# Adjacency-building phase rebuilt around bucket pairs: bf16 one-hots made four chunks at a time, four buffers spread over two tensors, new semaphore counts on the vector, scalar and tensor engines

A Trainium2 kernel in raw Bass, reviewed for correctness before it was run.

## The reference

~~~python
import numpy as np
import jax
import jax.numpy as jnp
def _softmax(x, axis=-1):
    return jax.nn.softmax(x, axis=axis)
def _gelu(x):
    return jax.nn.gelu(x, approximate=True)
def _silu(x):
    return jax.nn.silu(x)
def _sigmoid(x):
    return jax.nn.sigmoid(x)
def _layernorm(x, axis=-1, eps=1e-05):
    m = jnp.mean(x, axis=axis, keepdims=True)
    v = jnp.var(x, axis=axis, keepdims=True)
    return (x - m) / jnp.sqrt(v + eps)
def _scatter_add(tgt, idx, src, axis=0):
    return tgt.at[idx].add(src)
def _segment_sum(src, seg, n):
    return jax.ops.segment_sum(src, seg, n)
kernel_name = 'mk_gnn_preln_d4_gnn_r8_c2b613'
def setup_inputs(seed: int=0):
    np.random.seed(seed)
    _w = jnp.asarray
    def _rec_inputs():
        import jax
        import jax.numpy as jnp
        _gk = jax.random.key(seed)
        x = -8.776e-05 + 1 * jax.random.normal(jax.random.fold_in(_gk, 1), (1250, 512), jnp.float32)
        src = jax.random.randint(jax.random.fold_in(_gk, 2), (20000,), 0, 1250, jnp.int32)
        dst = jax.random.randint(jax.random.fold_in(_gk, 3), (20000,), 0, 1250, jnp.int32)
        _o = jnp.argsort(dst, stable=True)
        src = src[_o]
        dst = dst[_o]
        edge_type_2 = jax.random.randint(jax.random.fold_in(_gk, 14), (20000,), 0, 2, jnp.int32)
        edge_weight = jax.random.uniform(jax.random.fold_in(_gk, 15), (20000,), jnp.float32, 0.0, 0.0999999)
        node_vec = jax.random.uniform(jax.random.fold_in(_gk, 16), (1250,), jnp.float32, 0.0, 0.999988)
        return (x, src, dst, edge_type_2, edge_weight, node_vec)
    x, src, dst, edge_type_2, edge_weight, node_vec = _rec_inputs()
    def _L0_gnn_setup():
        import jax, jax.numpy as jnp
        import numpy as np
        NUM_RELATIONS = 2
        NUM_BASES = 30
        HIDDEN = 512
        N_NODES = 1250
        N_EDGES = 20000
        def rgcn_gate_layer(x, row, col, edge_type, basis, att, gate_w, root, bias):
            H = x.shape[1]
            w = jnp.einsum('rb,bio->rio', att, basis)
            x_j = x[col]
            msgs = []
            for r in range(NUM_RELATIONS):
                gate = jax.nn.sigmoid(x_j @ gate_w[r, :, 0])
                msgs.append(gate[:, None] * x_j @ w[r])
            msg = jnp.where((edge_type == 0)[:, None], msgs[0], msgs[1])
            agg = jax.ops.segment_sum(msg, row, num_segments=x.shape[0])
            return agg + x @ root + bias
        key = jax.random.key(seed)
        ks = jax.random.split(key, 16)
        H, R, B = (HIDDEN, NUM_RELATIONS, NUM_BASES)
        bound = 1.0 / np.sqrt(B * H)
        u = lambda k, shape: jax.random.uniform(k, shape, jnp.float32, -bound, bound)
        inp = {'x': jax.random.normal(ks[0], (N_NODES, H), jnp.float32), 'edge_index': jax.random.randint(ks[1], (2, N_EDGES), 0, N_NODES, jnp.int32), 'edge_type': jax.random.randint(ks[2], (N_EDGES,), 0, R, jnp.int32), 'basis1': u(ks[3], (B, H, H)), 'att1': u(ks[4], (R, B)), 'gate_w1': u(ks[5], (R, H, 1)), 'root1': u(ks[6], (H, H)), 'bias1': u(ks[7], (H,)), 'basis2': u(ks[8], (B, H, H)), 'att2': u(ks[9], (R, B)), 'gate_w2': u(ks[10], (R, H, 1)), 'root2': u(ks[11], (H, H)), 'bias2': u(ks[12], (H,))}
        return inp
    _L0_gnn_all = _L0_gnn_setup()
    _L0_gnn_in = {k: v for k, v in _L0_gnn_all.items() if k in ('basis1', 'att1', 'gate_w1', 'root1', 'bias1', 'basis2', 'att2', 'gate_w2', 'root2', 'bias2')}
    del _L0_gnn_all
    def _L1_gnn_setup():
        import jax, jax.numpy as jnp
        import numpy as np
        N_NODES = 6250
        N_EDGES = 50000
        DIM = 512
        def _graph_conv(x, W0, W1, b, diag, edge_vals, edge_src, edge_dst):
            n = x.shape[0]
            self_term = diag[:, None] * (x @ W0)
            msgs = edge_vals[:, None] * (x @ W1)[edge_src]
            neigh = jax.ops.segment_sum(msgs, edge_dst, num_segments=n)
            return jax.nn.relu(self_term + neigh + b)
        key = jax.random.key(seed)
        ks = jax.random.split(key, 10)
        scale = 1.0 / np.sqrt(DIM)
        return {'x': jax.random.normal(ks[0], (N_NODES, DIM), jnp.float32), 'W0_1': jax.random.normal(ks[1], (DIM, DIM), jnp.float32) * scale, 'W1_1': jax.random.normal(ks[2], (DIM, DIM), jnp.float32) * scale, 'b1': jnp.zeros((DIM,), jnp.float32), 'W0_2': jax.random.normal(ks[3], (DIM, DIM), jnp.float32) * scale, 'W1_2': jax.random.normal(ks[4], (DIM, DIM), jnp.float32) * scale, 'b2': jnp.zeros((DIM,), jnp.float32), 'diag': jax.random.uniform(ks[5], (N_NODES,), jnp.float32), 'edge_vals': jax.random.uniform(ks[6], (N_EDGES,), jnp.float32) * 0.1, 'edge_src': jax.random.randint(ks[7], (N_EDGES,), 0, N_NODES, jnp.int32), 'edge_dst': jax.random.randint(ks[8], (N_EDGES,), 0, N_NODES, jnp.int32)}
    _L1_gnn_all = _L1_gnn_setup()
    _L1_gnn_in = {k: v for k, v in _L1_gnn_all.items() if k in ('W0_1', 'W1_1', 'b1', 'W0_2', 'W1_2', 'b2')}
    del _L1_gnn_all
    def _L2_gnn_setup():
        import jax, jax.numpy as jnp
        import numpy as np
        N_NODES = 2500
        N_EDGES = 40000
        D = 512
        L = 3
        key = jax.random.key(seed)
        ks = jax.random.split(key, 6)
        x = jax.random.normal(ks[0], (N_NODES, D), dtype=jnp.float32)
        Ws_self = jax.random.normal(ks[1], (L, D, D), dtype=jnp.float32) * 0.05
        Ws_neigh = jax.random.normal(ks[2], (L, D, D), dtype=jnp.float32) * 0.05
        bs = jax.random.normal(ks[3], (L, D), dtype=jnp.float32) * 0.05
        src = jax.random.randint(ks[4], (N_EDGES,), 0, N_NODES, dtype=jnp.int64)
        dst = jax.random.randint(ks[5], (N_EDGES,), 0, N_NODES, dtype=jnp.int64)
        return {'x': x, 'Ws_self': Ws_self, 'Ws_neigh': Ws_neigh, 'bs': bs, 'src': src, 'dst': dst}
    _L2_gnn_all = _L2_gnn_setup()
    _L2_gnn_in = {k: v for k, v in _L2_gnn_all.items() if k in ('Ws_self', 'Ws_neigh', 'bs')}
    del _L2_gnn_all
    def _L3_gnn_setup():
        import jax, jax.numpy as jnp
        import numpy as np
        N_NODES = 2500
        N_EDGES = 25000
        IN_DIM = 512
        LATENT = 128
        HEADS = 4
        key = jax.random.key(seed)
        k1, k2, k3, k4 = jax.random.split(key, 4)
        x = jax.random.normal(k1, (N_NODES, IN_DIM), dtype=jnp.float32)
        edges = jax.random.randint(k2, (N_EDGES, 2), 0, N_NODES, dtype=jnp.int32)
        W = jax.random.uniform(k3, (HEADS, IN_DIM, LATENT), dtype=jnp.float32)
        a = jax.random.uniform(k4, (HEADS, 2 * LATENT), dtype=jnp.float32)
        return {'x': x, 'edges': edges, 'W': W, 'a': a}
    _L3_gnn_all = _L3_gnn_setup()
    _L3_gnn_in = {k: v for k, v in _L3_gnn_all.items() if k in ('W', 'a')}
    del _L3_gnn_all
    return {'x': x, 'src': src, 'dst': dst, 'edge_type_2': edge_type_2, 'edge_weight': edge_weight, 'node_vec': node_vec, 'L0_gnn_basis1': _L0_gnn_in['basis1'], 'L0_gnn_att1': _L0_gnn_in['att1'], 'L0_gnn_gate_w1': _L0_gnn_in['gate_w1'], 'L0_gnn_root1': _L0_gnn_in['root1'], 'L0_gnn_bias1': _L0_gnn_in['bias1'], 'L0_gnn_basis2': _L0_gnn_in['basis2'], 'L0_gnn_att2': _L0_gnn_in['att2'], 'L0_gnn_gate_w2': _L0_gnn_in['gate_w2'], 'L0_gnn_root2': _L0_gnn_in['root2'], 'L0_gnn_bias2': _L0_gnn_in['bias2'], 'L1_gnn_W0_1': _L1_gnn_in['W0_1'], 'L1_gnn_W1_1': _L1_gnn_in['W1_1'], 'L1_gnn_b1': _L1_gnn_in['b1'], 'L1_gnn_W0_2': _L1_gnn_in['W0_2'], 'L1_gnn_W1_2': _L1_gnn_in['W1_2'], 'L1_gnn_b2': _L1_gnn_in['b2'], 'L2_gnn_Ws_self': _L2_gnn_in['Ws_self'], 'L2_gnn_Ws_neigh': _L2_gnn_in['Ws_neigh'], 'L2_gnn_bs': _L2_gnn_in['bs'], 'L3_gnn_W': _L3_gnn_in['W'], 'L3_gnn_a': _L3_gnn_in['a']}
def reference(x, src, dst, edge_type_2, edge_weight, node_vec, L0_gnn_basis1, L0_gnn_att1, L0_gnn_gate_w1, L0_gnn_root1, L0_gnn_bias1, L0_gnn_basis2, L0_gnn_att2, L0_gnn_gate_w2, L0_gnn_root2, L0_gnn_bias2, L1_gnn_W0_1, L1_gnn_W1_1, L1_gnn_b1, L1_gnn_W0_2, L1_gnn_W1_2, L1_gnn_b2, L2_gnn_Ws_self, L2_gnn_Ws_neigh, L2_gnn_bs, L3_gnn_W, L3_gnn_a):
    import jax
    import jax.numpy as jnp
    def _L0_gnn_ref(x, edge_index, edge_type, basis1, att1, gate_w1, root1, bias1, basis2, att2, gate_w2, root2, bias2):
        import jax, jax.numpy as jnp
        import numpy as np
        NUM_RELATIONS = 2
        NUM_BASES = 30
        HIDDEN = 512
        N_NODES = 1250
        N_EDGES = 20000
        def rgcn_gate_layer(x, row, col, edge_type, basis, att, gate_w, root, bias):
            H = x.shape[1]
            w = jnp.einsum('rb,bio->rio', att, basis)
            x_j = x[col]
            msgs = []
            for r in range(NUM_RELATIONS):
                gate = jax.nn.sigmoid(x_j @ gate_w[r, :, 0])
                msgs.append(gate[:, None] * x_j @ w[r])
            msg = jnp.where((edge_type == 0)[:, None], msgs[0], msgs[1])
            agg = jax.ops.segment_sum(msg, row, num_segments=x.shape[0])
            return agg + x @ root + bias
        row, col = (edge_index[0], edge_index[1])
        h = jax.nn.relu(rgcn_gate_layer(x, row, col, edge_type, basis1, att1, gate_w1, root1, bias1))
        out = rgcn_gate_layer(h, row, col, edge_type, basis2, att2, gate_w2, root2, bias2)
        return out
    def _L1_gnn_ref(x, W0_1, W1_1, b1, W0_2, W1_2, b2, diag, edge_vals, edge_src, edge_dst):
        import jax, jax.numpy as jnp
        import numpy as np
        N_NODES = 6250
        N_EDGES = 50000
        DIM = 512
        def _graph_conv(x, W0, W1, b, diag, edge_vals, edge_src, edge_dst):
            n = x.shape[0]
            self_term = diag[:, None] * (x @ W0)
            msgs = edge_vals[:, None] * (x @ W1)[edge_src]
            neigh = jax.ops.segment_sum(msgs, edge_dst, num_segments=n)
            return jax.nn.relu(self_term + neigh + b)
        h = _graph_conv(x, W0_1, W1_1, b1, diag, edge_vals, edge_src, edge_dst)
        h = _graph_conv(h, W0_2, W1_2, b2, diag, edge_vals, edge_src, edge_dst)
        return (h + x) * 0.5
    def _L2_gnn_ref(x, Ws_self, Ws_neigh, bs, src, dst):
        import jax, jax.numpy as jnp
        import numpy as np
        N_NODES = 2500
        N_EDGES = 40000
        D = 512
        L = 3
        n = x.shape[0]
        deg = jax.ops.segment_sum(jnp.ones_like(dst, dtype=x.dtype), dst, num_segments=n)
        inv_deg = (1.0 / jnp.clip(deg, 1.0))[:, None]
        h = x
        n_layers = Ws_self.shape[0]
        for l in range(n_layers):
            neigh = jax.ops.segment_sum(h[src], dst, num_segments=n) * inv_deg
            h = h @ Ws_self[l] + neigh @ Ws_neigh[l] + bs[l]
            if l != n_layers - 1:
                h = jax.nn.relu(h)
        return h
    def _L3_gnn_ref(x, edges, W, a):
        import jax, jax.numpy as jnp
        import numpy as np
        N_NODES = 2500
        N_EDGES = 25000
        IN_DIM = 512
        LATENT = 128
        HEADS = 4
        num_heads, _, latent_dim = W.shape
        n_nodes = x.shape[0]
        h = jnp.einsum('hif,ni->hnf', W, x)
        src = edges[:, 0]
        dst = edges[:, 1]
        h_src = h[:, src]
        h_dst = h[:, dst]
        a_src, a_dst = (a[:, :latent_dim], a[:, latent_dim:])
        logits = jnp.einsum('hl,hel->he', a_src, h_src) + jnp.einsum('hl,hel->he', a_dst, h_dst)
        logits = jax.nn.leaky_relu(logits, negative_slope=0.2)
        lw = logits.T
        seg_max = jax.ops.segment_max(lw, src, num_segments=n_nodes)
        ex = jnp.exp(lw - seg_max[src])
        denom = jax.ops.segment_sum(ex, src, num_segments=n_nodes)
        attn = ex / denom[src]
        msg = attn[:, :, None] * jnp.transpose(h_dst, (1, 0, 2))
        agg = jax.ops.segment_sum(msg, src, num_segments=n_nodes)
        return agg.reshape(n_nodes, num_heads * latent_dim)
    edge_index = jnp.stack([src, dst])
    edge_index_t = jnp.stack([src, dst], axis=1)
    h = jnp.maximum(_layernorm(x, axis=-1), 0.0)
    x = x + _L0_gnn_ref(h, edge_index, edge_type_2, L0_gnn_basis1, L0_gnn_att1, L0_gnn_gate_w1, L0_gnn_root1, L0_gnn_bias1, L0_gnn_basis2, L0_gnn_att2, L0_gnn_gate_w2, L0_gnn_root2, L0_gnn_bias2)
    h = jnp.maximum(_layernorm(x, axis=-1), 0.0)
    x = x + _L1_gnn_ref(h, L1_gnn_W0_1, L1_gnn_W1_1, L1_gnn_b1, L1_gnn_W0_2, L1_gnn_W1_2, L1_gnn_b2, node_vec, edge_weight, src, dst)
    h = jnp.maximum(_layernorm(x, axis=-1), 0.0)
    x = x + _L2_gnn_ref(h, L2_gnn_Ws_self, L2_gnn_Ws_neigh, L2_gnn_bs, src, dst)
    h = jnp.maximum(_layernorm(x, axis=-1), 0.0)
    x = x + _L3_gnn_ref(h, edge_index_t, L3_gnn_W, L3_gnn_a)
    return x
_drawn_inputs = setup_inputs
def setup_inputs(seed=0):
    import zlib
    import numpy as np
    out = dict(_drawn_inputs(seed))
    spreads = {'L1_gnn_b1': (0.0, 2.0), 'L1_gnn_b2': (0.0, 2.0)}
    factors = {'edge_weight': 8.0,
     'node_vec': 6.218,
     'L0_gnn_basis1': 8.0,
     'L0_gnn_att1': 8.0,
     'L0_gnn_gate_w1': 8.0,
     'L0_gnn_root1': 8.0,
     'L0_gnn_bias1': 22.508,
     'L0_gnn_basis2': 8.0,
     'L0_gnn_att2': 8.0,
     'L0_gnn_gate_w2': 36.078,
     'L0_gnn_root2': 8.0,
     'L0_gnn_bias2': 22.011,
     'L1_gnn_W0_1': 4.626,
     'L1_gnn_W1_1': 4.925,
     'L1_gnn_W0_2': 4.228,
     'L1_gnn_W1_2': 4.06,
     'L2_gnn_bs': 35.272,
     'L3_gnn_a': 200.0,
     'L2_gnn_Ws_self': 7.787,
     'L2_gnn_Ws_neigh': 7.493,
     'L3_gnn_W': 8.0}
    for name, (base, spread) in spreads.items():
        noise = np.random.default_rng([zlib.crc32(name.encode()), seed]).standard_normal(out[name].shape)
        drawn = base * np.exp(spread * noise) if base else spread * noise
        out[name] = jnp.asarray(drawn.astype(out[name].dtype))
    for name, factor in factors.items():
        out[name] = (out[name] * factor).astype(out[name].dtype)
    return out
~~~

## The kernel before

This version passed the check below.

Parts that the change does not touch are left out, as marked.

~~~python
from contextlib import ExitStack
import numpy as np
import concourse.bass as bass
from concourse import mybir
F32 = mybir.dt.float32
BF16 = mybir.dt.bfloat16
I32 = mybir.dt.int32
ALU = mybir.AluOpType
ACT = mybir.ActivationFunctionType
AX = mybir.AxisListType
NODES, H, EDGES, HEADS, LAT = 1250, 512, 20000, 4, 128
P = 125
NT = NODES // P
KT = H // 128
EC = EDGES // P
BUCKETS = NT * NT
CAP = 256
SLOTS = BUCKETS * CAP
CHUNKS = SLOTS // 128
BASES = 30
LN_EPS = 1e-5
NEG = -3.0e38
SLOPE = 0.2
RGCN0, RGCN1, CONV0, CONV1, SAGE0, SAGE1, SAGE2, GAT = range(8)
LAYERS = [RGCN0, RGCN1, CONV0, CONV1, SAGE0, SAGE1, SAGE2]
# ... lines 26 to 33 left out
def vec_groups(l):
    return 0 if l == GAT else 1
def build(nc, a, out):
    ctx = ExitStack()
    with ctx:
        def sb(name, shape, dt=F32):
            return ctx.enter_context(nc.sbuf_tensor(name, shape, dt))
        def sem(name):
            return ctx.enter_context(nc.semaphore(name))
        def scratch(name, shape, dt):
            return nc.dram_tensor(name, shape, dt, kind="Internal").ap()
# ... lines 45 to 56 left out
        selfs = big[:, 12500:].rearrange("p (t f) -> p t f", t=NT)
        running = big[0:P, 0:BUCKETS * EC].rearrange("p (b c) -> p b c", b=BUCKETS)
        zr = sb("zr", [128, 15360])
        parts = zr[:, :].bitcast(BF16).rearrange("p (r s k f) -> p r s k f", r=2, s=3, k=NT)
        zfull = zr[:, 0:NT * H].rearrange("p (k f) -> p k f", k=NT)
        hot = zr[0:P, 0:8000].bitcast(BF16).rearrange("p (b c) -> p b c", b=BUCKETS)
        basis_ring = zr[:, 8000:8000 + 4096].rearrange("p (n k f) -> p n k f", n=4, k=2)
        rk = zr[:, 12096:15360]
        h_all = sb("h_all", [128, NT, H])
        stage_w = h_all[:, 0:5, :].rearrange("p a b -> p (a b)")[:, 0:2500].rearrange("p (n k c) -> p n k c", n=2, k=NT)
        stage_c = h_all[:, 5:8, :].rearrange("p a b -> p (a b)")[:, 0:1250].bitcast(BF16).rearrange("p (n k c) -> p n k c", n=2, k=NT)
        wts = sb("wts", [128, 3, KT, H])
        hT = sb("hT", [128, 2, KT, P])
        bias = sb("bias", [128, 2, H])
        work = sb("work", [128, 8, H])
        zt = work[:, 0:2]
        xin = work[:, 2:4]
        hin = work[:, 4:6]
        ht_tmp = work[:, 6:8]
        onehots = work[:, :, :].rearrange("p a b -> p (a b)").bitcast(BF16)[:, 0:8 * 6 * 128].rearrange("p (n v c) -> p n v c", n=8, v=6)
        edges = sb("edges", [128, 2240])
        rec = edges[0:P, 0:640].rearrange("p (c f) -> p c f", f=4)
        slot = edges[0:P, 640:800].bitcast(I32)
        table = edges[:, 800:1600].rearrange("p (j f) -> p j f", f=4)
        wpart = edges[:, 1600:2200].rearrange("p (s j) -> p s j", s=3)
        basis2_ring = edges[:, 0:2048].rearrange("p (n k f) -> p n k f", n=2, k=2)
        raw_in = edges[0:P, 0:640]
        raw_node = edges[0:P, 640:960].rearrange("p (v c) -> p v c", v=2)
        raw_type = edges[0:P, 960:1280].rearrange("p (v c) -> p v c", v=2)
        raw_w = edges[0:P, 1280:1760].rearrange("p (s c) -> p s c", s=3)
        rel_node = edges[0:P, 1760:2080].rearrange("p (v c) -> p v c", v=2)
        tile_base = edges[0:P, 2080:2080 + NT]
        rest_row = work[:, :, :].rearrange("p a b -> p (a b)")[0:P, 1024:1024 + NODES].bitcast(BF16).rearrange("p (v c) -> p v c", v=2)
        ident = sb("ident", [128, 128])
        hT_flat = hT[:, :, :, :].rearrange("p a k c -> p (a k c)")
        diag = hT_flat[:, 0:512].rearrange("p (n c) -> p n c", n=4)
        tri = hT_flat[:, 512:640]
        ones_f = hT_flat[:, 640:768]
        rest_slab = hT_flat[0:P, 0:625].bitcast(BF16).rearrange("p (k c) -> p k c", k=NT)
        iota_c = sb("iota_c", [128, 128], BF16)
        ones_bf = sb("ones_bf", [128, EC], BF16)
        att = sb("att", [128, 2, 2 * BASES])
        gate_w = sb("gate_w", [128, 2, KT, 2])
# ... lines 100 to 107 left out
        ps = ctx.enter_context(nc.psum_tensor("ps", [128, 8, 512], F32))
# ... lines 109 to 139 left out
        var_ready = sem("var_ready")
        std_ready = sem("std_ready")
        hin_in = [sem(f"hin_in{n}") for n in range(2)]
        weights_in = sem("weights_in")
        w2_ready = sem("w2_ready")
        node_in = sem("node_in")
        h_ready = sem("h_ready")
        transposed = sem("transposed")
        hT_ready = sem("hT_ready")
        zact_mm = sem("zact_mm")
        zact_out = sem("zact_out")
        zvec_mm = sem("zvec_mm")
        zvec_out = sem("zvec_out")
        split_done = sem("split_done")
        agg_mm = sem("agg_mm")
        agg_out = sem("agg_out")
        x_stored = [sem(f"x_stored{n}") for n in range(2)]
        hin_stored = sem("hin_stored")
        wpart_ready = sem("wpart_ready")
        hot_ready = sem("hot_ready")
        hot_typed = sem("hot_typed")
        hot_used = sem("hot_used")
        pair_act = sem("pair_act")
        pair_vec = sem("pair_vec")
        stage_out = [sem(f"stage_out{n}") for n in range(2)]
        typed_stored = sem("typed_stored")
        count_in = sem("count_in")
        slab_in = [sem(f"slab_in{n}") for n in range(4)]
        deg_mm = sem("deg_mm")
        deg_out = sem("deg_out")
        gat_in = sem("gat_in")
        score_ready = sem("score_ready")
        score_tr = sem("score_tr")
        score_row = sem("score_row")
        rows_stored = sem("rows_stored")
        adrow_in = sem("adrow_in")
        max_ready = sem("max_ready")
        headrow_in = [sem(f"headrow_in{n}") for n in range(2)]
        typed_in = sem("typed_in")
        x3_in = sem("x3_in")
        pos_ready = sem("pos_ready")
        neg_ready = sem("neg_ready")
        below = sem("below")
        expd = sem("expd")
        attn = sem("attn")
        attn_used = sem("attn_used")
        head_mm = sem("head_mm")
        head_out = sem("head_out")
        stored = sem("stored")
        gat_typed = sem("gat_typed")
        def slab(n):
            return big[0:P, 6250 + 1250 * (n % 4):6250 + 1250 * (n % 4) + 1250]
        hh = zr[:, 0:NT * HEADS * (LAT + 1)].rearrange("p (t h f) -> p t h f", t=NT, h=HEADS)
        z0 = NT * HEADS * (LAT + 1)
        head_rows = zr[:, z0:z0 + 5000].rearrange("p (n v c) -> p n v c", n=2, v=2)
        ad_rows = zr[:, z0:z0 + 5000].rearrange("p (h c) -> p h c", h=HEADS)
        pos_t = h_all[:, :, :].rearrange("p a b -> p (a b)")[:, 0:3750].rearrange("p (n c) -> p n c", n=3)
        total_row = h_all[:, :, :].rearrange("p a b -> p (a b)")[0:P, 3750:5000]
        neg_t = zr[:, z0 + 5000:z0 + 7500].rearrange("p (n c) -> p n c", n=2)
        neg_vec = work[:, :, :].rearrange("p a b -> p (a b)")[0:P, 4096 - NODES:4096]
        attn_t = zr[:, z0 + 7500:z0 + 10000].rearrange("p (n c) -> p n c", n=2)
        type1_in = zr[0:P, 7680:7680 + 6250].bitcast(BF16).rearrange("p (k n) -> p k n", k=NT)
        a_both = work[:, 0:2, :]
        score = work[:, 2, 0:8 * NT].rearrange("p (t v) -> p t v", v=8)
        top = work[:, 3, 0:4 * NT].rearrange("p (t v) -> p t v", v=4)
        bucket = rk[0:P, 1600:1760]
        totals = rk[0:P, 1760:1860]
        before = rk[0:P, 1860:1960]
        rank = rk[0:P, 1960:2120]
        high = rk[0:P, 2120:2280]
        score2 = work[:, 5, 0:8 * NT].rearrange("p (t v) -> p t v", v=8)
        minus_dst = work[:, 4, 192:192 + 4 * NT].rearrange("p (t v) -> p t v", v=4)
        minus_slope_dst = work[:, 4, 128:128 + 4 * NT].rearrange("p (t v) -> p t v", v=4)
        rden = work[:, 4, 64:64 + NT]
        score_rows = wts[0:8 * NT, 0, 0, 0:P]
        block = ctx.enter_context(nc.Block())
        def overflowed(eng):
            eng.wait_ge(overflow_ready, 1)
            return eng.value_load(overflow[0:1, 0:1], min_val=0, max_val=1)
        def rest_tiles_before(l):
            return NT * sum(not is_conv(m) for m in range(l))
        def rest_before(l):
            n = NT * sum(2 if is_rgcn(m) else 1 if is_sage(m) else 0 for m in range(l))
            return n + (NT if l > SAGE0 else 0)
        def rows(ap2d, t):
            return ap2d[t * P:(t + 1) * P, :]
        def z_before(l, kind):
            return NT * sum(kind(m) for m in range(l))
        def agg_before(l):
            return NT * l
        def splits_before(l):
            return NT * sum(2 if is_rgcn(m) else 1 if is_sage(m) else 0 for m in range(l))
        def loads_before(l):
            return sum(4 if is_rgcn(m) or m == GAT else 3 for m in range(l))
# ... lines 234 to 238 left out
        NBAS = 2 * BASES
        @block.sync
        def _(sp):
# ... lines 242 to 254 left out
            with sp.If(general == 0):
                sp.dma_start(table, table_d.rearrange("(p j) f -> p j f", p=128)).then_inc(table_in, 16)
                for qd in range(NT):
                    sp.wait_ge(pair_act, 5 * (qd + 1))
                    sp.dma_start(weight_d[qd], stage_w[0:P, qd % 2].rearrange("p k c -> p (k c)")).then_inc(stage_out[qd % 2], 16)
                    sp.dma_start(count_d[:, qd, :], stage_c[0:P, qd % 2].rearrange("p k c -> p (k c)")).then_inc(stage_out[qd % 2], 16)
                for n in range(2):
                    sp.wait_ge(stage_out[n], 16 * NT)
            with sp.Else():
# ... lines 264 to 266 left out
                with sp.Fori(0, NT) as qd:
                    sp.wait_ge(pair_vec, 5 * qd + 6)
                    sp.dma_start(weight_d[bass.ds(qd, 1)].rearrange("o p n -> p (o n)"), stage_w[0:P, 0].rearrange("p k c -> p (k c)")).then_inc(row_stored, 16)
                    sp.dma_start(total_d[:, bass.ds(qd, 1), :].rearrange("p o n -> p (o n)"), stage_w[0:P, 1].rearrange("p k c -> p (k c)")).then_inc(row_stored, 16)
# ... lines 271 to 285 left out
            def count_rest(r, t):
                return count_rest_d[:, t, :].rearrange("p (k c) -> p k c", k=NT)
            sp.wait_ge(pair_vec, NT * NT // 2)
            sp.dma_start(typed_d, adj[0:P]).then_inc(typed_stored, 16)
            with sp.If(general != 0):
# ... lines 291 to 347 left out
        def _(pool):
# ... lines 349 to 355 left out
            pool.iota(iota_c[:, :], [[1, 128]], base=0, channel_multiplier=0,
                      allow_small_or_imprecise_dtypes=True).then_inc(const_ready, 1)
            pool.memset(table, -1.0).then_inc(pool_step, 1)
            pool.wait_ge(pool_step, 3)
            pool.affine_select(out=ident[:, :], in_=ident[:, :], compare_op=ALU.not_equal, fill=1.0,
                               base=0, pattern=[[-1, 128]], channel_multiplier=1).then_inc(const_ready, 1)
            pool.affine_select(out=tri[:, :], in_=tri[:, :], compare_op=ALU.is_gt, fill=0.0,
                               base=0, pattern=[[1, 128]], channel_multiplier=-1).then_inc(const_ready, 1)
            pool.dma_start(table_d.rearrange("(p j) f -> p j f", p=128), table).then_inc(table_clear, 16)
            def load_layer(l):
                if is_rgcn(l):
                    s = str(l + 1)
                    pool.dma_start(wts[:, 2], a["L0_gnn_root" + s].rearrange("(k p) f -> p k f", p=128)).then_inc(weights_in, 16)
                    pool.dma_start(bias[:, l % 2], a["L0_gnn_bias" + s].partition_broadcast(128)).then_inc(weights_in, 16)
                    for r in range(2):
                        with nc.allow_non_contiguous_dma(reason="512 gate weights"):
                            pool.dma_start(gate_w[:, l % 2, :, r], a["L0_gnn_gate_w" + s][r].rearrange("(k p) o -> p (k o)", p=128)).then_inc(weights_in, 16)
                elif is_conv(l):
                    s = str(l - CONV0 + 1)
                    pool.dma_start(wts[:, 0], a["L1_gnn_W1_" + s].rearrange("(k p) f -> p k f", p=128)).then_inc(weights_in, 16)
                    pool.dma_start(wts[:, 2], a["L1_gnn_W0_" + s].rearrange("(k p) f -> p k f", p=128)).then_inc(weights_in, 16)
                    pool.dma_start(bias[:, l % 2], a["L1_gnn_b" + s].partition_broadcast(128)).then_inc(weights_in, 16)
                elif is_sage(l):
                    pool.dma_start(wts[:, 0], a["L2_gnn_Ws_neigh"][l - SAGE0].rearrange("(k p) f -> p k f", p=128)).then_inc(weights_in, 16)
                    pool.dma_start(wts[:, 2], a["L2_gnn_Ws_self"][l - SAGE0].rearrange("(k p) f -> p k f", p=128)).then_inc(weights_in, 16)
                    pool.dma_start(bias[:, l % 2], a["L2_gnn_bs"][l - SAGE0].partition_broadcast(128)).then_inc(weights_in, 16)
                else:
# ... lines 383 to 437 left out
        def _(pe):
            pe.wait_ge(const_ready, 6)
            def prefix_product():
                pe.wait_ge(totals_ready, 1)
                pe.matmul(ps[0:P, 4, 0:BUCKETS], lhsT=tri[0:P, 0:P], rhs=totals, start=True, stop=True)
                pe.matmul(ps[:, 4, 128:128 + BUCKETS], lhsT=ones_f[0:P, :], rhs=totals, start=True, stop=True).then_inc(prefix_ready, 1)
            for n in range(NBAS):
                kh, b = divmod(n, BASES)
# ... lines 446 to 477 left out
            def weight_products(l):
# ... lines 479 to 484 left out
                for t in range(NT):
# ... lines 486 to 489 left out
                    if is_rgcn(l):
                        product(act_bank(qa)[:, 0:2], l, t, lambda k: gate_w[:, l % 2, k, :]).then_inc(zact_mm, 1)
                        for r in range(2):
                            product(act_bank(qa + 1 + r), l, t, lambda k: wts[:, r, k, :]).then_inc(zact_mm, 1)
                    else:
                        last = product(act_bank(qa), l, t, lambda k: wts[:, 0, k, :])
# ... lines 496 to 500 left out
            def aggregate(l):
# ... lines 502 to 507 left out
                if not is_conv(l):
                    with pe.If(general != 0):
# ... lines 510 to 513 left out
                        for t in range(NT):
                            if rest_tiles_before(l) + t:
                                pe.wait_ge(rest_out, rest_tiles_before(l) + t)
                            for r in range(rels):
                                pe.wait_ge(rest_in, 16 * (first + t * rels + r + 1))
                                for k in range(NT):
                                    for s in range(3):
                                        last = pe.matmul(ps[0:P, 6, :], lhsT=rest_slab[:, k, :], rhs=parts[0:P, r, s, k, :],
                                                         start=(r == 0 and k == 0 and s == 0),
                                                         stop=(r == rels - 1 and k == NT - 1 and s == 2))
                                last.then_inc(rest_used, 1)
                        pe.wait_ge(rest_out, rest_tiles_before(l) + NT)
                for t in range(NT):
# ... lines 527 to 533 left out
                        for k in range(NT):
                            last = pe.matmul(bank, lhsT=slab(n)[:, k * P:(k + 1) * P], rhs=zfull[0:P, k, :],
                                             start=(k == 0), stop=(k == NT - 1))
                    else:
                        rels = 2 if is_rgcn(l) else 1
                        for r in range(rels):
                            for k in range(NT):
                                lhsT = adj[0:P, r, k, t * P:(t + 1) * P] if is_rgcn(l) else adj[0:P, 0, t, k * P:(k + 1) * P]
                                for s in range(3):
                                    last = pe.matmul(bank, lhsT=lhsT, rhs=parts[0:P, r, s, k, :],
                                                     start=(r == 0 and k == 0 and s == 0),
                                                     stop=(r == rels - 1 and k == NT - 1 and s == 2))
                    last.then_inc(agg_mm, 1)
            weight_products(RGCN0)
            pe.wait_ge(zact_out, z_before(RGCN1, act_groups))
            pe.wait_ge(zvec_out, z_before(RGCN1, vec_groups))
            general = overflowed(pe)
            with pe.If(general == 0):
                for b in range(BUCKETS):
                    pe.wait_ge(hot_typed, b + 1)
                    if b >= 8 and b % 2 == 0:
                        pe.wait_ge(pair_act, b // 2 - 3)
                        pe.wait_ge(pair_vec, b // 2 - 3)
                    for v, (left, right) in enumerate((((1,), (0,)), ((5,), (0,)), ((0,), (1,)), ((0,), (2, 3, 4)))):
                        for j in range(2):
                            n = (2 * b + j) % 8
                            for i, rr in enumerate(right):
                                last = pe.matmul(ps[:, b % 8, v * P:(v + 1) * P], lhsT=onehots[:, n, left[0], :],
                                                 rhs=onehots[:, n, rr, 0:P], start=(j == 0 and i == 0),
                                                 stop=(j == 1 and i == len(right) - 1))
                    last.then_inc(hot_used, 1)
                pe.wait_ge(pair_act, BUCKETS // 2)
                pe.wait_ge(pair_vec, BUCKETS // 2)
            with pe.Else():
                with pe.Fori(0, NT) as qd:
                    with pe.Fori(0, NT // 2) as qp:
                        pe.wait_ge(pair_vec, 5 * qd + qp + 1)
                        for bb in range(2):
                            def chunk(c, first, last_one):
                                pe.wait_ge(chunk_hot, (10 * qd + 2 * qp + bb) * EC + c + 2)
                                for v, (left, right) in enumerate((((1, 0), (0,)), ((0, 5), (0,)), ((0, 0), (1,)), ((0, 0), (2, 3, 4)))):
                                    for rr in right:
                                        last = pe.matmul(ps[:, bb, v * P:(v + 1) * P], lhsT=onehots[0:P, left[0], left[1], :],
                                                         rhs=onehots[0:P, 0, rr, 0:P], start=first and v == 0,
                                                         stop=last_one, skip_group_check=True)
                                last.then_inc(chunk_used, 1)
                            chunk(0, True, False)
                            with pe.Fori(1, EC - 1) as c:
                                chunk(c, False, False)
                            chunk(EC - 1, False, True)
                pe.wait_ge(pair_vec, BUCKETS // 2 + 1)
            aggregate(RGCN0)
            for l in LAYERS[1:]:
# ... lines 587 to 624 left out
        def _(act):
# ... lines 626 to 635 left out
            for n in range(NBAS):
# ... lines 637 to 641 left out
                for r in range(2):
                    last = act.activation(diag[:, 2 * (n % 2) + r, :], ident[:, :], ACT.Copy,
                                          scale=att[:, 0, r * BASES + b:r * BASES + b + 1])
                last.then_inc(diag_ready, 1)
            copy_half(1)
            for t in range(NT):
                std(t)
            def copy_hT(l, t):
                g = NT * l + t
                act.wait_ge(transposed, g + 1)
                if g >= 2:
                    wait_tiles(act, g - 1)
                act.activation(hT[:, g % 2].rearrange("p k c -> p (k c)"), ps[:, g % 2, 0:KT * P], ACT.Copy).then_inc(hT_ready, 1)
            def empty_groups(l):
                s = splits_before(l)
                copy_hT(l, 0)
                for t in range(NT):
# ... lines 659 to 666 left out
                    for r in range(2 if is_rgcn(l) else 1):
                        act.wait_ge(zact_mm, q + 1)
                        bank = ps[0:P, 2 + q % 2, :]
                        if is_conv(l):
                            act.activation(zfull[0:P, t, :], bank, ACT.Copy).then_inc(zact_out, 1)
                        elif l == GAT:
                            act.activation(hh[0:P, t, :, 0:LAT], bank.rearrange("p (h f) -> p h f", h=HEADS), ACT.Copy).then_inc(zact_out, 1)
                        else:
                            scale = gates[0:P, t % 2, r:r + 1] if is_rgcn(l) else 1.0
                            if s >= 2:
                                act.wait_ge(split_done, s - 1)
                            act.activation(zt[0:P, s % 2], bank, ACT.Copy, scale=scale)
                            act.activation(parts[0:P, r, 0, t, :], bank, ACT.Copy, scale=scale).then_inc(zact_out, 1)
                            s += 1
                        q += 1
            empty_groups(RGCN0)
            def empty_pair(m):
                qd, qp = divmod(m, NT // 2)
                act.wait_ge(hot_used, 2 * m + 2)
                bank = 2 * m % 8
                def blk(v):
                    return ps[0:P, bank:bank + 2, v * P:(v + 1) * P]
                act.activation(adj[0:P, 1, qd, 2 * qp * P:2 * (qp + 1) * P].rearrange("p (n c) -> p n c", n=2), blk(1), ACT.Copy)
                if qp == 0 and qd >= 2:
                    act.wait_ge(stage_out[qd % 2], 32 * (qd // 2))
                act.activation(stage_c[0:P, qd % 2, 2 * qp:2 * qp + 2, :], blk(2), ACT.Copy)
                act.activation(stage_w[0:P, qd % 2, 2 * qp:2 * qp + 2, :], blk(3), ACT.Copy).then_inc(pair_act, 1)
            general = overflowed(act)
            with act.If(general == 0):
                for b in range(BUCKETS):
                    act.wait_ge(hot_ready, b + 1)
                    for j in (2 * b, 2 * b + 1):
                        last = act.activation(onehots[:, j % 8, 5, :], onehots[:, j % 8, 1, :], ACT.Copy, scale=table[:, j, 2:3])
                    last.then_inc(hot_typed, 1)
                    if b % 2 and b >= 3:
                        empty_pair((b - 3) // 2)
                empty_pair(BUCKETS // 2 - 1)
            for l in LAYERS[1:]:
                empty_groups(l)
                if l in (RGCN1, CONV1, SAGE2):
                    blk0 = NT * ((RGCN1, CONV1, SAGE2).index(l) + 1)
                    for t in range(NT):
                        std(blk0 + t)
            empty_groups(GAT)
            for n in range(2):
                act.wait_ge(score_tr, n + 1)
                if n:
                    act.wait_ge(rows_stored, 16 * NT)
                act.activation(score_rows, ps[0:8 * NT, 6, 0:P], ACT.Copy).then_inc(score_row, 1)
            def below_pos(i):
                h, k = divmod(i, NT)
                if k == 0:
                    act.wait_ge(headrow_in[h % 2], 32 * (h // 2 + 1))
                if i >= 3:
                    act.wait_ge(attn, i - 2)
# ... lines 722 to 727 left out
            for i in range(HEADS * NT):
                act.wait_ge(below, i + 1)
                act.activation(pos_t[0:P, i % 3], pos_t[0:P, i % 3], ACT.Exp, scale=-1.0).then_inc(expd, 1)
                if i + 2 < HEADS * NT:
                    below_pos(i + 2)
        @block.vector
        def _(dve):
# ... lines 735 to 757 left out
            step(dve.tensor_reduce(fullest[:, :], ps[:, 4, 128:128 + BUCKETS], AX.X, ALU.max))
            dve.tensor_scalar(overflow[:, :], fullest[:, :], CAP + 0.5, None, ALU.is_ge).then_inc(overflow_ready, 1)
            for b in range(BUCKETS):
                last = dve.tensor_tensor_scan(running[:, b, :], ones_bf[0:P, :], hot[:, b, :], before[:, b:b + 1], ALU.mult, ALU.add)
# ... lines 762 to 769 left out
            def norm_relu(q, xt, ht):
# ... lines 771 to 774 left out
                step(dve.tensor_scalar(ht, xt, mv[0:P, 0:1], mv[0:P, 3:4], ALU.subtract, ALU.mult))
                dve.tensor_scalar(ht, ht, 0.0, None, ALU.max).then_inc(h_ready, 1)
            for t in range(NT):
                dve.wait_ge(x_in[t % 2], 16 * (t // 2 + 1))
# ... lines 779 to 781 left out
            def self_terms_and_splits(l):
                s = splits_before(l)
                dve.wait_ge(weights_in, 16 * loads_before(l + 1))
                for t in range(NT):
                    q = z_before(l, act_groups) + act_groups(l) * t
                    for r in range(0 if is_conv(l) else 2 if is_rgcn(l) else 1):
                        dve.wait_ge(zact_out, q + (2 if is_rgcn(l) else 1) + r)
                        step(dve.tensor_tensor(zt[0:P, s % 2], zt[0:P, s % 2], parts[0:P, r, 0, t, :], ALU.subtract))
                        step(dve.tensor_copy(parts[0:P, r, 1, t, :], zt[0:P, s % 2]))
                        dve.tensor_tensor(parts[0:P, r, 2, t, :], zt[0:P, s % 2], parts[0:P, r, 1, t, :], ALU.subtract).then_inc(split_done, 1)
                        s += 1
                    qv = z_before(l, vec_groups) + t
                    dve.wait_ge(zvec_mm, qv + 1)
                    bank = ps[0:P, 4 + qv % 2, :]
                    if is_conv(l):
                        dve.scalar_tensor_tensor(selfs[0:P, t], bank, node_scale[0:P, t:t + 1], bias[0:P, l % 2, :],
                                                 ALU.mult, ALU.add).then_inc(zvec_out, 1)
                    else:
                        dve.tensor_tensor(selfs[0:P, t], bank, bias[0:P, l % 2, :], ALU.add).then_inc(zvec_out, 1)
            def epilogue(l, t):
# ... lines 802 to 811 left out
                if l in (RGCN0, CONV0, SAGE0, SAGE1):
                    dve.tensor_scalar(h_all[0:P, t], tmp, 0.0, None, ALU.max).then_inc(h_ready, 1)
                    return
                q = NT * ((RGCN1, CONV1, SAGE2).index(l) + 1) + t
# ... lines 816 to 825 left out
            def add_rests(l):
# ... lines 827 to 830 left out
                with dve.If(general != 0):
                    for t in range(NT):
                        dve.wait_ge(rest_used, first + (t + 1) * rels)
                        if is_sage(l):
                            dve.scalar_tensor_tensor(selfs[0:P, t], ps[0:P, 6, :], inv_deg[0:P, t:t + 1], selfs[0:P, t], ALU.mult, ALU.add).then_inc(rest_out, 1)
                        else:
                            dve.tensor_tensor(selfs[0:P, t], ps[0:P, 6, :], selfs[0:P, t], ALU.add).then_inc(rest_out, 1)
                    dve.wait_ge(rest_out, rest_tiles_before(l) + NT)
            self_terms_and_splits(RGCN0)
            def all_edges():
# ... lines 841 to 860 left out
                dve.engine_nop().then_inc(chunk_used, 1)
                dve.engine_nop().then_inc(pair_vec, 1)
                with dve.Fori(0, NT) as qd:
                    with dve.Fori(0, NT // 2) as qp:
# ... lines 865 to 870 left out
                        for bb in range(2):
# ... lines 872 to 874 left out
                            with dve.Fori(0, EC) as c:
                                wait_marks()
                                dve.wait_ge(chunk_used, (10 * qd + 2 * qp + bb) * EC + c + 1)
                                src, dst = rel_node[:, 0, bass.ds(c, 1)], rel_node[:, 1, bass.ds(c, 1)]
                                dve.tensor_scalar(onehots[0:P, 0, 0, :], iota_c[0:P, :], src, None, ALU.is_equal)
                                dve.tensor_scalar(onehots[0:P, 0, 1, :], iota_c[0:P, :], dst, None, ALU.is_equal)
                                for s in range(3):
                                    dve.tensor_scalar(onehots[0:P, 0, 2 + s, :], iota_c[0:P, :], dst, raw_w[:, s, bass.ds(c, 1)], ALU.is_equal, ALU.mult)
                                dve.tensor_scalar(onehots[0:P, 0, 5, :], iota_c[0:P, :], dst, raw_type[:, 1, bass.ds(c, 1)], ALU.is_equal, ALU.mult)
                                dve.tensor_scalar(onehots[0:P, 1, 0, :], iota_c[0:P, :], dst, raw_type[:, 0, bass.ds(c, 1)], ALU.is_equal, ALU.mult).then_inc(chunk_hot, 1)
                        dve.wait_ge(chunk_used, (10 * qd + 2 * qp + 2) * EC + 1)
                        def blk(v):
                            return ps[0:P, 0:2, v * P:(v + 1) * P]
                        def cols(ap):
                            return ap[:, bass.ds(qp * (2 * P), 2 * P)].rearrange("p (n c) -> p n c", n=2)
                        total = cols(stage_w[0:P, 1].rearrange("p k c -> p (k c)"))
                        for v in range(3):
# ... lines 892 to 898 left out
                            wait_marks()
                            mark(dve.tensor_tensor(rest, blk(v), near, ALU.subtract))
                        mark(dve.tensor_copy(total, blk(0)))
                        wait_marks()
                        dve.tensor_tensor(total, total, blk(1), ALU.add)
                        dve.tensor_copy(cols(stage_w[0:P, 0].rearrange("p k c -> p (k c)")), blk(3)).then_inc(pair_vec, 1)
                    dve.wait_ge(row_stored, 96 * qd + 96)
            def untyped_pair(m):
                qd, qp = divmod(m, NT // 2)
                bank = 2 * m % 8
                dve.wait_ge(pair_act, m + 1)
                at = (slice(0, P), slice(None))
                cols = slice(2 * qp * P, 2 * (qp + 1) * P)
                dve.tensor_tensor(adj[0:P, 0, qd, cols].rearrange("p (n c) -> p n c", n=2), ps[0:P, bank:bank + 2, 0:P],
                                  adj[0:P, 1, qd, cols].rearrange("p (n c) -> p n c", n=2), ALU.subtract).then_inc(pair_vec, 1)
            general = overflowed(dve)
            steps_before = steps[0]
            with dve.If(general == 0):
                dve.wait_ge(table_in, 16)
                wbf, wrest = ht_tmp[:, 0, 0:CHUNKS // 2].bitcast(BF16), ht_tmp[:, 1, 0:CHUNKS]
                step(dve.tensor_copy(wbf, table[:, :, 3]))
                step(dve.tensor_copy(wpart[:, 0, :], wbf))
                step(dve.tensor_tensor(wrest, table[:, :, 3], wpart[:, 0, :], ALU.subtract))
                step(dve.tensor_copy(wbf, wrest))
                step(dve.tensor_copy(wpart[:, 1, :], wbf))
                step(dve.tensor_tensor(wpart[:, 2, :], wrest, wpart[:, 1, :], ALU.subtract))
                for b in range(BUCKETS):
                    if b >= 4:
                        dve.wait_ge(hot_used, b - 3)
                    for j in (2 * b, 2 * b + 1):
                        dve.tensor_scalar(onehots[:, j % 8, 0, :], iota_c[:, :], table[:, j, 0:1], None, ALU.is_equal)
                        dve.tensor_scalar(onehots[:, j % 8, 1, :], iota_c[:, :], table[:, j, 1:2], None, ALU.is_equal)
                        for s in range(3):
                            last = dve.tensor_scalar(onehots[:, j % 8, 2 + s, :], iota_c[:, :], table[:, j, 1:2], wpart[:, s, j:j + 1],
                                                     ALU.is_equal, ALU.mult)
                    last.then_inc(hot_ready, 1)
                    if b % 2 and b >= 3:
                        untyped_pair((b - 3) // 2)
                untyped_pair(BUCKETS // 2 - 1)
                for n in range(2):
                    dve.wait_ge(stage_out[n], 16 * NT)
            with dve.Else():
                dve.engine_nop().then_inc(dve_step, steps[0] - steps_before)
                all_edges()
            add_rests(RGCN0)
            wait_tiles(dve, NT)
            for t in range(NT):
                for n in range(6 * t, 6 * t + 6):
                    b, kh = divmod(n, 2)
                    dve.wait_ge(basis2_in[n % 2], 16 * (n // 2 + 1))
                    if n >= 2:
                        dve.wait_ge(basis2_used, n - 1)
                    for r in range(2):
                        w = wts[:, r, 2 * kh:2 * kh + 2, :]
                        coef = att[:, 1, r * BASES + b:r * BASES + b + 1]
                        if b == 0:
                            last = dve.tensor_scalar(w, basis2_ring[:, n % 2], coef, None, ALU.mult)
                        else:
                            last = dve.scalar_tensor_tensor(w, basis2_ring[:, n % 2], coef, w, ALU.mult, ALU.add)
                    last.then_inc(basis2_used, 1)
                epilogue(RGCN0, t)
            dve.wait_ge(basis2_used, 2 * BASES)
            dve.engine_nop().then_inc(w2_ready, 1)
            for l in LAYERS[1:]:
# ... lines 963 to 965 left out
                if l == SAGE0:
                    dve.wait_ge(deg_mm, 1)
                    step(dve.tensor_copy(inv_deg[0:P, :], ps[0:P, 6, 0:NT]))
                    with dve.If(general != 0):
                        dve.wait_ge(rest_used, rest_before(l) + NT)
                        dve.tensor_tensor(inv_deg[0:P, :], inv_deg[0:P, :], ps[0:P, 7, 0:NT], ALU.add).then_inc(rest_degree, 1)
                        dve.wait_ge(rest_degree, 1)
                    step(dve.tensor_scalar(inv_deg[0:P, :], inv_deg[0:P, :], 1.0, None, ALU.max))
                    dve.reciprocal(inv_deg[0:P, :], inv_deg[0:P, :]).then_inc(deg_out, 1)
                    dve.wait_ge(deg_out, 1)
# ... lines 976 to 1001 left out
            dve.tensor_tensor(score2[0:P, :, 0:4], top[0:P], score[0:P, :, 4:8], ALU.subtract)
            dve.scalar_tensor_tensor(score2[0:P, :, 4:8], score[0:P, :, 4:8], -SLOPE, top[0:P], ALU.mult, ALU.add).then_inc(score_ready, 1)
            def finish_head(h):
                dve.wait_ge(attn_used, NT * (h + 1))
# ... lines 1006 to 1026 left out
            def attention(count, ready):
                smaller(0)
                for i in range(HEADS * NT):
# ... lines 1030 to 1034 left out
                    ready(i)
                    dve.tensor_tensor(attn_t[0:P, i % 2], pos_t[0:P, i % 3], count(i), ALU.mult).then_inc(attn, 1)
                    if i % NT == 1 and i > NT:
                        finish_head(i // NT - 1)
# ... lines 1039 to 1045 left out
_INS = ["x", "src", "dst", "edge_type_2", "edge_weight", "node_vec",
# ... lines 1047 to 1050 left out
def kernel(**inputs):
# ... lines 1052 to 1055 left out
    for name in _INS:
        arr = np.ascontiguousarray(inputs[name])
        arrays[f"in_{name}"] = arr
        args[name] = nc.dram_tensor(f"in_{name}", arr.shape, mybir.dt.from_np(arr.dtype), kind="ExternalInput").ap()
    out = nc.dram_tensor("out_x", (NODES, H), F32, kind="ExternalOutput").ap()
# ... lines 1061 to 1064 left out
~~~

## The change

The phase that turns the bucketed edge table into dense adjacency blocks spends many small vector and scalar instructions on one-hot matrices, one chunk at a time. The change copies node ids, type and the three weight parts to bf16 once. It then builds all six one-hot variants of a bucket pair (four chunks) with two broadcast `tensor_tensor` instructions. The scalar engine no longer makes the typed one-hot and only empties PSUM. Four pair buffers, two in `work` and two in the idle `wts[:, 0:2]`, keep the tensor engine fed.

~~~diff
--- before.py
+++ after.py
@@ -72,14 +72,16 @@
         zt = work[:, 0:2]
         xin = work[:, 2:4]
         hin = work[:, 4:6]
         ht_tmp = work[:, 6:8]
-        onehots = work[:, :, :].rearrange("p a b -> p (a b)").bitcast(BF16)[:, 0:8 * 6 * 128].rearrange("p (n v c) -> p n v c", n=8, v=6)
+        onehots = work[:, :, :].rearrange("p a b -> p (a b)").bitcast(BF16)[:, 0:2 * 6 * 128].rearrange("p (n v c) -> p n v c", n=2, v=6)
         edges = sb("edges", [128, 2240])
         rec = edges[0:P, 0:640].rearrange("p (c f) -> p c f", f=4)
         slot = edges[0:P, 640:800].bitcast(I32)
         table = edges[:, 800:1600].rearrange("p (j f) -> p j f", f=4)
-        wpart = edges[:, 1600:2200].rearrange("p (s j) -> p s j", s=3)
+        iota4 = edges[:, 0:256].bitcast(BF16).rearrange("p (c j) -> p c j", j=4)
+        node_bf = edges[:, 1600:1800].bitcast(BF16).rearrange("p (v j) -> p v j", v=2)
+        coef_bf = edges[:, 1800:2200].bitcast(BF16).rearrange("p (v j) -> p v j", v=4)
         basis2_ring = edges[:, 0:2048].rearrange("p (n k f) -> p n k f", n=2, k=2)
         raw_in = edges[0:P, 0:640]
         raw_node = edges[0:P, 640:960].rearrange("p (v c) -> p v c", v=2)
         raw_type = edges[0:P, 960:1280].rearrange("p (v c) -> p v c", v=2)
@@ -154,11 +156,9 @@
         agg_mm = sem("agg_mm")
         agg_out = sem("agg_out")
         x_stored = [sem(f"x_stored{n}") for n in range(2)]
         hin_stored = sem("hin_stored")
-        wpart_ready = sem("wpart_ready")
         hot_ready = sem("hot_ready")
-        hot_typed = sem("hot_typed")
         hot_used = sem("hot_used")
         pair_act = sem("pair_act")
         pair_vec = sem("pair_vec")
         stage_out = [sem(f"stage_out{n}") for n in range(2)]
@@ -186,8 +186,12 @@
         head_mm = sem("head_mm")
         head_out = sem("head_out")
         stored = sem("stored")
         gat_typed = sem("gat_typed")
+        def pair_hot(m):
+            home = work if m % 4 < 2 else wts[:, 0:2]
+            flat = home.rearrange("p r k f -> p (r k f)") if m % 4 >= 2 else home[:, :, :].rearrange("p a b -> p (a b)")
+            return flat.bitcast(BF16)[:, 3072 * (m % 2):3072 * (m % 2 + 1)].rearrange("p (v c j) -> p v c j", v=6, c=128)
         def slab(n):
             return big[0:P, 6250 + 1250 * (n % 4):6250 + 1250 * (n % 4) + 1250]
         hh = zr[:, 0:NT * HEADS * (LAT + 1)].rearrange("p (t h f) -> p t h f", t=NT, h=HEADS)
         z0 = NT * HEADS * (LAT + 1)
@@ -548,20 +552,21 @@
             pe.wait_ge(zact_out, z_before(RGCN1, act_groups))
             pe.wait_ge(zvec_out, z_before(RGCN1, vec_groups))
             general = overflowed(pe)
             with pe.If(general == 0):
-                for b in range(BUCKETS):
-                    pe.wait_ge(hot_typed, b + 1)
-                    if b >= 8 and b % 2 == 0:
-                        pe.wait_ge(pair_act, b // 2 - 3)
-                        pe.wait_ge(pair_vec, b // 2 - 3)
-                    for v, (left, right) in enumerate((((1,), (0,)), ((5,), (0,)), ((0,), (1,)), ((0,), (2, 3, 4)))):
-                        for j in range(2):
-                            n = (2 * b + j) % 8
-                            for i, rr in enumerate(right):
-                                last = pe.matmul(ps[:, b % 8, v * P:(v + 1) * P], lhsT=onehots[:, n, left[0], :],
-                                                 rhs=onehots[:, n, rr, 0:P], start=(j == 0 and i == 0),
-                                                 stop=(j == 1 and i == len(right) - 1))
+                for m in range(BUCKETS // 2):
+                    pe.wait_ge(hot_ready, m + 1)
+                    if m >= 4:
+                        pe.wait_ge(pair_act, m - 3)
+                        pe.wait_ge(pair_vec, m - 3)
+                    hots = pair_hot(m)
+                    for b in range(2):
+                        for v, (left, right) in enumerate(((1, (0,)), (5, (0,)), (0, (1,)), (0, (2, 3, 4)))):
+                            for j in range(2):
+                                for i, rr in enumerate(right):
+                                    last = pe.matmul(ps[:, 2 * (m % 4) + b, v * P:(v + 1) * P], lhsT=hots[:, left, :, 2 * b + j],
+                                                     rhs=hots[:, rr, 0:P, 2 * b + j], start=(j == 0 and i == 0),
+                                                     stop=(j == 1 and i == len(right) - 1))
                     last.then_inc(hot_used, 1)
                 pe.wait_ge(pair_act, BUCKETS // 2)
                 pe.wait_ge(pair_vec, BUCKETS // 2)
             with pe.Else():
@@ -681,9 +686,9 @@
                         q += 1
             empty_groups(RGCN0)
             def empty_pair(m):
                 qd, qp = divmod(m, NT // 2)
-                act.wait_ge(hot_used, 2 * m + 2)
+                act.wait_ge(hot_used, m + 1)
                 bank = 2 * m % 8
                 def blk(v):
                     return ps[0:P, bank:bank + 2, v * P:(v + 1) * P]
                 act.activation(adj[0:P, 1, qd, 2 * qp * P:2 * (qp + 1) * P].rearrange("p (n c) -> p n c", n=2), blk(1), ACT.Copy)
@@ -692,16 +697,10 @@
                 act.activation(stage_c[0:P, qd % 2, 2 * qp:2 * qp + 2, :], blk(2), ACT.Copy)
                 act.activation(stage_w[0:P, qd % 2, 2 * qp:2 * qp + 2, :], blk(3), ACT.Copy).then_inc(pair_act, 1)
             general = overflowed(act)
             with act.If(general == 0):
-                for b in range(BUCKETS):
-                    act.wait_ge(hot_ready, b + 1)
-                    for j in (2 * b, 2 * b + 1):
-                        last = act.activation(onehots[:, j % 8, 5, :], onehots[:, j % 8, 1, :], ACT.Copy, scale=table[:, j, 2:3])
-                    last.then_inc(hot_typed, 1)
-                    if b % 2 and b >= 3:
-                        empty_pair((b - 3) // 2)
-                empty_pair(BUCKETS // 2 - 1)
+                for m in range(BUCKETS // 2):
+                    empty_pair(m)
             for l in LAYERS[1:]:
                 empty_groups(l)
                 if l in (RGCN1, CONV1, SAGE2):
                     blk0 = NT * ((RGCN1, CONV1, SAGE2).index(l) + 1)
@@ -914,27 +913,28 @@
             general = overflowed(dve)
             steps_before = steps[0]
             with dve.If(general == 0):
                 dve.wait_ge(table_in, 16)
-                wbf, wrest = ht_tmp[:, 0, 0:CHUNKS // 2].bitcast(BF16), ht_tmp[:, 1, 0:CHUNKS]
-                step(dve.tensor_copy(wbf, table[:, :, 3]))
-                step(dve.tensor_copy(wpart[:, 0, :], wbf))
-                step(dve.tensor_tensor(wrest, table[:, :, 3], wpart[:, 0, :], ALU.subtract))
-                step(dve.tensor_copy(wbf, wrest))
-                step(dve.tensor_copy(wpart[:, 1, :], wbf))
-                step(dve.tensor_tensor(wpart[:, 2, :], wrest, wpart[:, 1, :], ALU.subtract))
-                for b in range(BUCKETS):
-                    if b >= 4:
-                        dve.wait_ge(hot_used, b - 3)
-                    for j in (2 * b, 2 * b + 1):
-                        dve.tensor_scalar(onehots[:, j % 8, 0, :], iota_c[:, :], table[:, j, 0:1], None, ALU.is_equal)
-                        dve.tensor_scalar(onehots[:, j % 8, 1, :], iota_c[:, :], table[:, j, 1:2], None, ALU.is_equal)
-                        for s in range(3):
-                            last = dve.tensor_scalar(onehots[:, j % 8, 2 + s, :], iota_c[:, :], table[:, j, 1:2], wpart[:, s, j:j + 1],
-                                                     ALU.is_equal, ALU.mult)
-                    last.then_inc(hot_ready, 1)
-                    if b % 2 and b >= 3:
-                        untyped_pair((b - 3) // 2)
+                dve.tensor_copy(iota4, iota_c[:, :].unsqueeze(2).broadcast_to([128, 128, 4]))
+                dve.tensor_copy(node_bf, table[:, :, 0:2].rearrange("p j v -> p v j"))
+                dve.tensor_copy(coef_bf[:, 3, :], table[:, :, 2])
+                wrest = ht_tmp[:, 0, 0:CHUNKS]
+                step(dve.tensor_copy(coef_bf[:, 0, :], table[:, :, 3]))
+                step(dve.tensor_tensor(wrest, table[:, :, 3], coef_bf[:, 0, :], ALU.subtract))
+                step(dve.tensor_copy(coef_bf[:, 1, :], wrest))
+                step(dve.tensor_tensor(coef_bf[:, 2, :], wrest, coef_bf[:, 1, :], ALU.subtract))
+                for m in range(BUCKETS // 2):
+                    if m >= 4:
+                        dve.wait_ge(hot_used, m - 3)
+                    hots = pair_hot(m)
+                    chunks = slice(4 * m, 4 * m + 4)
+                    step(dve.tensor_tensor(hots[:, 0:2], iota4.unsqueeze(1).broadcast_to([128, 2, 128, 4]),
+                                           node_bf[:, :, chunks].unsqueeze(2).broadcast_to([128, 2, 128, 4]), ALU.is_equal))
+                    dve.tensor_tensor(hots[:, 2:6], hots[:, 1:2].broadcast_to([128, 4, 128, 4]),
+                                      coef_bf[:, :, chunks].unsqueeze(2).broadcast_to([128, 4, 128, 4]), ALU.mult).then_inc(hot_ready, 1)
+                    if m >= 2:
+                        untyped_pair(m - 2)
+                untyped_pair(BUCKETS // 2 - 2)
                 untyped_pair(BUCKETS // 2 - 1)
                 for n in range(2):
                     dve.wait_ge(stage_out[n], 16 * NT)
             with dve.Else():
~~~

## The check

The check is the build for the chip, then a run in the instruction-level simulator with its race detector on. The run must end, and the outputs must be finite and agree with the reference within bounds. The ways it can end:

A. it passes
B. a data race: two accesses to the same memory (SBUF, PSUM or DRAM) that nothing orders, a PSUM bank conflict among them
C. a semaphore race: a wait that different increments can meet, or an increment or clear that is not ordered with a wait and can change what the wait sees
D. deadlock or hang: instructions wait on each other for ever, whether the build finds the cycle, the simulator stops, or the run times out
E. NaN or inf turns up in an output or on the way
F. wrong values: finite, but they differ from the reference by more than the check allows
G. a read of memory that was never written or still holds another tile's data, or an access out of bounds
H. the build refuses the kernel: no space, an operand or instruction that the hardware rules do not allow, or a check of the builder such as low-precision accumulation
I. the chip stops the program with an error

## The review, before the run

**Reuse of `wts[:, 0:2]` (highest risk).** This region held the RGCN0 relation weights.
- The old code first overwrote it after `wait_tiles(dve, NT)`; pair 2 now writes it earlier.
- DVE has already run `self_terms_and_splits(RGCN0)`. Its last `dve.wait_ge(zact_out, q + 2 + r)` is at t=9, r=1, with q=27, so it waits for 30.
- ACT raises that count only after `zact_mm` for the same product, so every PE read of `wts[:, 0]` and `wts[:, 1]` is ordered before the write.
- The RGCN1 root load goes to `wts[:, 2]`, which is disjoint.
- The later basis2 products overwrite the region after `untyped_pair(49)`. That waits for `pair_act` 50, hence `hot_used` 50.

**Buffer geometry.** A pair takes 6·128·4 = 3072 bf16, or 1536 words.
- Two pairs in `work` cover words 0–3071, the old `onehots` footprint. `wrest` begins at word 3072 (`ht_tmp`).
- `wts[:, 0:2]` has 4096 words and 3072 are used.
- m%4 selects four distinct homes. DVE waits `hot_used, m - 3` before rewriting the slot of pair m-4.
- The shrunken `onehots` keeps n=0 and n=1, the only indices seen in the overflow path.

**Aliases in `edges`.** `node_bf` (1600–1800) and `coef_bf` (1800–2200) replace `wpart` exactly and miss `table` (800–1600).
- `iota4` (0–256) lies on `rec`. It is written after `dve.wait_ge(table_in, 16)`, and the table load must follow the scatter that reads `rec`.
- `basis2_ring` also covers this range. It already had to wait for the table to be finished, so nothing is reused sooner.

**DVE read-after-write.** `iota4`, `node_bf` and `coef_bf[:, 3]` carry no increment of their own. Four `step` instructions follow in the same queue before any use. Inside the loop `hots[:, 0:2]` is wrapped in `step` before `hots[:, 1:2]` is read. The overflow branch adds `steps[0] - steps_before`, now 4+50 = 54, so the counts stay equal.

**Counts and deadlock.**
- `hot_ready`, `hot_used`, `pair_act` and `pair_vec` all end at 50.
- PE at pair m needs `pair_vec` m-3. DVE reached m-2 before giving `hot_ready` m+1.
- DVE in `untyped_pair(m - 2)` needs PE pair m-2, whose one-hots are already published.
- The two calls after the loop finish pairs 48 and 49.
- Each `stage_out` gets 5·32 = 160 = 16·NT. SP's wait of 5·(qd+1) on `pair_act` is unchanged.

**PSUM.** Banks 2·(m%4)+b equal the old b%8. Reuse waits for both emptiers of pair m-4. DVE reads a bank only after ACT has finished with it (`pair_act, m + 1`). Groups within a bank run one after another, so the whole-bank clear of accumulate bits, which the Trainium skill's PSUM page describes, harms no open group.

**ACT ordering.** ACT lost its direct wait on `hot_ready`. It now sees DVE through `hot_used`, since PE waits `hot_ready` first. Its writes to `adj` and the staging areas stay ordered.

**Indices and numerics.**
- Chunk 4m+2b+j belongs to bucket 2m+b, as before.
- Variants 2–4 are the weight parts and 5 is the type, matching the PE tuple.
- Node ids below 128 are exact in bf16. The weight split rounds to the same values, and 0/1 times a bf16 value is exact.
- Empty slots hold -1, which matches no iota value. Every element of a pair buffer is written.

**Operand shapes.** The broadcast inputs such as `coef_bf[:, :, chunks].unsqueeze(2)` need three free dims, [4,128,4]. The skill's page on DVE scalar operands and state gives tensor-tensor three 3-D patterns, which fits with nothing spare. PE operands step 4 elements along the row, which is legal. All DVE inputs start at partition 0.

**Least trust.** The broadcast `tensor_tensor` operands, at the dimension limit, deserve the least trust. After them come any left-out lines that might still use the removed `hot_typed` or the old `hot_used` scale. A shared wait on either would already have hung the overflow path, which raises neither.

Chances: A 84, B 5, C 1, D 2, E 1, F 2, G 1, H 4, I 0.

Forecast: A.

## The result

The version passed the check.

## Why

The run passed with the race detector on, so the pass bears directly on ordering. The lines below give the reasons; no run with a piece left out is shown.

**New home in `wts[:, 0:2]`.** Pairs 2 and 3 are written there without a `hot_used` wait, since `if m >= 4` skips them. Safety comes from earlier in the DVE stream. `dve.wait_ge(zact_out, q + (2 if is_rgcn(l) else 1) + r)` reaches 27+2+1 = 30 at t=9, r=1, taking three groups per tile. ACT gives those increments only after `act.wait_ge(zact_mm, q + 1)`, so PE has finished the relation-weight products. At the far end, `untyped_pair(BUCKETS // 2 - 1)` waits for `pair_act` 50, and ACT reached that only after `hot_used` 50. The basis2 products overwrite the region later in the same DVE stream. The `stage_out` waits after it order them as well, since SP starts its last two stores only after `pair_act` 50.

**Four-slot rotation.** Pair m rewrites the slot of pair m-4, which PE has finished when `hot_used` is m-3. The line is `dve.wait_ge(hot_used, m - 3)`. With m-4 in its place, that line alone would not order the write after PE's last read. The trip before orders it as well: its `untyped_pair(m - 3)` waits for `pair_act` m-2, which ACT gives only after `hot_used` m-2.

**Rescaled counts.** `hot_used` now rises once per pair, to 50, and ACT waits `m + 1`. Keeping the old `2 * m + 2` would have stopped the pipeline. In trip m=4, DVE raises `hot_ready` to 5 and then, in `untyped_pair(2)`, waits for `pair_act` 3; its sixth `hot_ready` comes after that. ACT, in `empty_pair(2)`, would wait for `hot_used` 6 before raising `pair_act` to 3. PE cannot pass 5, so none could move. This is counted from the code, not run.

**PSUM.** Pair m uses banks 2·(m%4) and the next one. PE waits for `pair_act` and `pair_vec` at m-3, so both readers have left pair m-4. DVE reads a pair only after `pair_act, m + 1`, so ACT and DVE do not meet in one bank. Column groups within a bank are issued to completion one after another, so a later `start` has no open sum to damage.

**Read-after-write on DVE.** `hots[:, 0:2]` is wrapped in `step` before the second instruction reads `hots[:, 1:2]`. The copies into `iota4`, `node_bf` and `coef_bf[:, 3]` are unmarked, but four `step` instructions follow before their first use.

**Values.** Node ids below 128, the -1 of an empty slot and the 0/1 type are exact in bf16. Each weight part rounds to the same bf16 value as before: parts 0 and 1 already rounded in the split, and part 2 used to round when the one-hot was written and now rounds into `coef_bf[:, 2]`. Multiplying by 0 or 1 adds no error. `coef_bf` rows 0 to 3 land in variants 2 to 5, which the PE tuple expects. Chunk 4m+2b+j belongs to bucket 2m+b.

**Not settled.** The wait that keeps `basis2_ring` off `table`, `iota4` and `coef_bf` is SP's `pair_vec` wait for `NT * NT // 2`, but the loads that have to follow it are in left-out lines, as is the path from the scatter that reads `rec` to `table_in`. The pass says both orders were adequate in this run. Nothing shows whether the overflow branch ran. A bucket averages 200 edges against `CAP` 256, so this input probably took the normal branch. The 54 added to `dve_step` in the other branch would then be untested.

## On a chip

The Trainium skill's PSUM page says two engines in one bank and quadrant raise an error on silicon, and its VectorE page says back-to-back dependent VectorE instructions can read stale data; the code places semaphore waits at the bank hand-overs, and its `step` (definition left out) at the dependent pairs. A simulator pass does not show chip timing, nor the cost of matmul operands that step four elements. No chip run is shown.

## The review in hindsight

The forecast was right. What decided it was following `wts[:, 0:2]` from the last RGCN0 product through `zact_out` 30 to the first pair write, then matching four slots against `hot_used, m - 3`. The counts of 50 and the lead of `hot_ready` over `untyped_pair(m - 2)` closed the deadlock question.

One argument was loose. "A shared wait on either would already have hung the overflow path" covers only waits outside both branches; a left-out wait inside the normal branch is not excluded by it. For `hot_typed` a stale use would also have shown up sooner: its definition was removed, so the Python name would be undefined at build.

"The table load must follow the scatter that reads `rec`" was an inference about left-out lines. It was reasonable, since the table comes from that scatter, and the pass agrees with it. Naming the broadcast operands as least trusted was fair: they use all three free dimensions, and the build accepted them.

## What to carry to other kernels

When a change coarsens the unit a semaphore counts, recompute every wait on it in every engine, and check both the final total and the first few trips. When a buffer moves into another tensor's idle space, trace the last reader before it and the first writer after it. A broadcast vector operand needs its remaining dimensions counted against the instruction's limit, which the Trainium skill's page on DVE scalar operands and state gives as three 3-D patterns for tensor-tensor.
